# A change to a kernel

A Trainium2 kernel in raw Bass. Each change is traced through the code before it is run; then its result is given, and at the end why.

## The inputs

From the reference program:

~~~python
kernel_name = 'mk_vit_tower_d1_tok_img768_r4_bcff3e'
~~~

The reference program's inputs, by name, type and shape:

~~~text
x: float32 [128, 3, 224, 224]
L0_tok_ln1_g: float32 [768]
L0_tok_ln1_b: float32 [768]
L0_tok_W: float32 [768, 192]
L0_tok_b: float32 [192]
L0_tok_ln2_g: float32 [192]
L0_tok_ln2_b: float32 [192]
L0_attn_w_attn: float32 [192, 576]
L0_attn_b_attn: float32 [576]
L0_attn_w_proj: float32 [192, 192]
L0_attn_b_proj: float32 [192]
L0_attn_rel_emb: float32 [511, 16]
L0_ffn_g1: float32 [192]
L0_ffn_b1: float32 [192]
L0_ffn_g2: float32 [192]
L0_ffn_b2: float32 [192]
L0_ffn_Wr: float32 [192]
L0_ffn_br: float32 []
L0_ffn_Wq: float32 [192, 192]
L0_ffn_bq: float32 [192]
L0_ffn_Wk: float32 [192, 192]
L0_ffn_bk: float32 [192]
L0_ffn_Wv: float32 [192, 192]
L0_ffn_bv: float32 [192]
L0_ffn_Wo: float32 [192, 192]
L0_ffn_bo: float32 [192]
L0_ffn_Wm: float32 [192, 192]
L0_ffn_bm: float32 [192]
L0_ffn_W1: float32 [192, 768]
L0_ffn_bf1: float32 [768]
L0_ffn_W2: float32 [768, 192]
L0_ffn_bf2: float32 [192]
~~~

## The kernel

This version passes the check below. Parts that the changes do not touch are left out, as marked.

~~~python
from contextlib import ExitStack
import concourse.bass as bass
from concourse import mybir
F32 = mybir.dt.float32
F32R = mybir.dt.float32r
BF16 = mybir.dt.bfloat16
ALU = mybir.AluOpType
ACT = mybir.ActivationFunctionType
AX = mybir.AxisListType
B, C, IMG = 128, 3, 224
PS = 16
GR = IMG // PS
T = GR * GR
# ... lines 14 to 26 left out
NG = 3
QSCALE = DH ** -0.5
TOPZ = 16.635532
RING = dict(S0=0, S1=1, S2=2, S3=3, S4=0, S5=1, S6=2, S7=3, S8=0, A0=1, A1=2, B0=3, A2=0, A3=1,
            B1=2, A4=3, A5=0, B2=1)
# ... lines 32 to 34 left out
PT_ACT = ("A1", "B0", "B1", "A4", "A5", "B2")
PAIRS = ((0, 0), (0, 1), (1, 0), (2, 2), (2, 3))
SEMS = dict(
    x_in=len(XROWS) * 16, out_done=16, kz_in=8 * 16, q_in=2 * 16,
    tok_mm=1, sqs_mm=1, zT_mm=1, score_mm=1, mrow_mm=1, usum_mm=1, kk_mm=1, vv_mm=1, aT_mm=1, kq_mm=1, v_mm=1,
# ... lines 40 to 42 left out
    tok_var=1, tok_y=1, y_stat=1, y_norm=1, h1_stat=1, a_sb=1, aTs_sb=1, kqlo_sb=1,
# ... lines 44 to 46 left out
    sq_sb=1, aT_sb=1, kqhi_sb=1, v_sb=1, probs=9, pT_act=len(PT_ACT), yhi_sb=2,
# ... lines 48 to 55 left out
def build(nc, ins, out):
    W = dict(ins)
    with ExitStack() as ctx:
        ctx.enter_context(nc.allow_non_contiguous_dma(reason="small weights, once"))
        def sb(name, shape, dt=F32):
            return ctx.enter_context(nc.sbuf_tensor(name, shape, dt))
        sem = {name: ctx.enter_context(nc.semaphore(name)) for name in SEMS}
        one = {name: ctx.enter_context(nc.semaphore(name)) for name in
               ("w_in", "w_in_act", "consts_made", "zeroed", "w_scaled", "w_sums", "w_ready", "p1_zeroed", "tok_in", "tok_in_act",
                "tok_scaled", "stores_zeroed", "tok_sums", "tok_ready")}
        banks = ctx.enter_context(nc.psum_tensor("banks", [128, 8 * 512], F32))
        bank = [banks[:, 512 * i:512 * i + 512] for i in range(8)]
# ... lines 68 to 74 left out
        lo_rows = sb("lo_rows", [128, 1])
# ... lines 76 to 124 left out
        h1 = sb("h1", [HT, 2, D])
        h1b = sb("h1b", [HT, 2, D])
        bn_a = sb("bn_a", [HT, 2, 6])
        mv_a = sb("mv_a", [HT, 2, 2])
        ve3 = sb("ve3", [HT, 2])
        rstd3 = sb("rstd3", [HT, 2])
        a_row = sb("a_row", [HT, 2, D])
        aT = sb("aT", [128, 3, T], F32R)
        probs2 = sb("probs2_", [128, NG, T])
        kq = sb("kq", [128, 2, NG, T], F32R)
        qparts = sb("qparts", [128, NG, T], F32R)
        table_out = sb("table_out", [1, 1])
        kz = sb("kz", [128, 4, 2, NG, T], F32R)
        v_sb = sb("v_sb", [128, 2, NH, 32])
        negmax = sb("negmax", [HT, NG, 2, 4])
        den = sb("den", [HT, NG, 2, 4])
        rden = sb("rden", [HT, NG, 2, 4])
        p0 = sb("p0", [128, NH, HT])
        p1 = sb("p1", [128, NH, T])
# ... lines 144 to 150 stand in the diff
        mv_f = sb("mv_f", [HT, 2, 2])
        vef = sb("vef", [HT, 2, 2])
        rstdf = sb("rstdf", [HT, 2])
        rstd0 = sb("rstd0", [HT, 2])
        eps0 = sb("eps0", [HT, 2])
        f0 = sb("f0", [HT, 2, D])
        z0 = sb("z0", [HT, 2, D])
        nTs = sb("nTs", [128, 3, T], F32R)
        zclip = sb("zclip", [HT, T])
        limits = sb("limits", [HT, 2])
        nbr = sb("nbr", [HT, 1])
        zi = sb("zi", [HT, 2])
        scratch = sb("scratch", [128, 4 * T])
        scr = scratch[:].rearrange("p (a t) -> p a t", a=4)
        rank = sb("rank", [HT, 2])
        keep = sb("keep", [HT, 2])
        sel = sb("sel", [HT, 2, SELP])
        ez = sb("ez", [HT, 2])
        ez1 = sb("ez1", [HT, 2])
# ... lines 170 to 234 left out
        def after(name, image, j=None):
            k = SEMS[name]
            return image * k + (k if j is None else j)
        def all_before(name, image):
            return image * SEMS[name]
        def steps(eng, step):
# ... lines 241 to 243 left out
            with eng.Fori(1, B - 3) as k:
                step(k, k + 1, k + 2, k + 3, True, True, True, True, True)
            step(B - 3, B - 2, B - 1, B, False, True, True, True, True)
            step(B - 2, B - 1, B, B + 1, False, False, True, True, True)
            step(B - 1, B, B + 1, B + 2, False, False, False, True, True)
        def evacuation(name):
            act = name in PT_ACT
            return ("pT_act" if act else "pT_dve",
                    sum((o in PT_ACT) == act for o in PT[:PT.index(name) + 1]))
# ... lines 253 to 322 left out
        def _(sp):
            load_x(sp, 0)
            for dst, src in tok_by_sp:
                sp.dma_start(dst, src).then_inc(one["tok_in"], 16)
            sp.wait_ge(one["zeroed"], 1)
            for dst, src in by_sp:
                sp.dma_start(dst, src).then_inc(one["w_in"], 16)
            def prefetch(j, image):
                sp.wait_ge(sem["tok_mm"], after("tok_mm", j))
                sp.wait_ge(sem["sq_sb"], after("sq_sb", j))
                load_x(sp, image)
            def store(j):
                sp.wait_ge(sem["out_sb"], after("out_sb", j))
                sp.dma_start(out[j].rearrange("(t p) d -> p t d", p=HT),
                             out_row[:]).then_inc(sem["out_done"], 16)
            def place_keys(n):
                sp.wait_ge(sem["kqlo_sb"], after("kqlo_sb", n))
                for s in range(4):
                    for r in range(2):
                        at = 64 * r + DH * s
                        sp.dma_start(kz[at:at + DH, s].bitcast(F32),
                                     kq[DH * s:DH * s + DH].bitcast(F32)).then_inc(
                                         sem["kz_in"], 16)
                for part in range(2):
# ... lines 347 to 363 stand in the diff
        def _(gp):
            for t in (bv, out_row, p0, fwq, fwo):
                gp.memset(t[:], 0.0)
            gp.drain().then_inc(one["zeroed"], 1)
            gp.memset(ident[:], 0.0)
            gp.memset(identh[:], 0.0)
            gp.memset(tri[:], 0.0)
            gp.memset(tie[:], 1e-37)
            gp.memset(mrow[:], 1.0)
            gp.memset(slot_of[:], 1.0)
            gp.memset(stack32[:], 0.0)
            gp.memset(same_dim, 0.0)
            gp.memset(ones[:], 1.0)
            gp.memset(epsc[:], EPS)
            gp.memset(nhalf[:], -0.5)
            gp.memset(eps0[:], EPS * EPS / (1.0 + EPS))
            gp.memset(kk[:], 0.0)
            gp.drain()
            gp.memset(tokw[:], 1.0)
# ... lines 383 to 386 left out
            def select(t, op, fill, base, mult, pattern):
                gp.affine_select(out=t, in_=t, compare_op=op, fill=fill, base=base,
                                 pattern=pattern, channel_multiplier=mult)
# ... lines 390 to 404 left out
            gp.drain().then_inc(one["consts_made"], 1)
# ... lines 406 to 416 left out
            gp.drain().then_inc(one["stores_zeroed"], 1)
            gp.wait_ge(one["w_ready"], 1)
# ... lines 419 to 424 left out
            def step(k, m, n, l, head, front, back, tail, again):
# ... lines 426 to 429 left out
                def normalised(u):
# ... lines 431 to 434 left out
                    gp.tensor_tensor(
                        heads, heads,
                        rden[:, g, t, s0:s0 + sn].unsqueeze(2).broadcast_to([HT, sn, w]),
                        ALU.mult).then_inc(sem["pnorm_sb"], 1)
                if head:
# ... lines 440 to 442 left out
                    gp.tensor_tensor(xv[96:128, :, 4:6], xv[32:64, :, 6:8],
                                     ones[32:64, 0:1].unsqueeze(1).broadcast_to([32, T, 2]),
                                     ALU.mult)
                    gp.drain().then_inc(sem["xlast_sb"], 1)
                if head:
# ... lines 448 to 471 left out
                if head:
                    gp.wait_ge(sem["tok_var"], after("tok_var", l))
                    rstd(var1[:], ve1[:], rstd1[:], "tok_rstd")
                if back:
                    gp.wait_ge(sem["rden2_sb"], after("rden2_sb", m))
                    gp.tensor_tensor(probs2[:], probs2[:],
                                     rden2[:].unsqueeze(2).broadcast_to([128, NG, T]),
                                     ALU.mult).then_inc(sem["pn2_sb"], 1)
                if front:
                    normalised(6)
                if head:
# ... lines 483 to 488 left out
                if head:
                    gp.wait_ge(sem["y_norm"], after("y_norm", l))
                    gp.tensor_tensor(y_row[:], y_row[:], both(ln2g), ALU.mult)
                    gp.drain()
                    gp.tensor_tensor(h1[:], y_row[:], both(ln2b), ALU.add).then_inc(sem["h1_sb"], 1)
                if head:
# ... lines 495 to 517 left out
        def _(pe):
            mm = pe.matmul
            pe.wait_ge(one["tok_in"], 16 * len(tok_by_sp))
            pe.wait_ge(one["tok_in_act"], 16 * len(tok_by_act))
            pe.wait_ge(one["consts_made"], 1)
            pe.wait_ge(one["tok_scaled"], 1)
# ... lines 524 to 529 left out
            last.then_inc(one["tok_sums"], 1)
            pe.wait_ge(one["w_in"], 16 * len(by_sp))
            pe.wait_ge(one["w_in_act"], 16 * len(by_act))
            pe.wait_ge(one["w_scaled"], 1)
# ... lines 534 to 555 left out
            last.then_inc(one["w_sums"], 1)
            pe.wait_ge(one["tok_ready"], 1)
            def rows_to_cols(b, src, name):
                for chunk, (lo, hi) in enumerate(KC):
                    for t in range(2):
                        c0 = chunk * T + t * HT
                        last = pe.transpose(bank[b][0:hi - lo, c0:c0 + HT], src[:, t, lo:hi],
                                            ident[0:HT, 0:HT])
                last.then_inc(sem[name], 1)
            def cols_to_rows(b, src, w, name):
                for t in range(2):
                    for i, (p, wpart) in enumerate(PAIRS):
                        last = mm(bank[b][0:HT, t * D:(t + 1) * D],
                                  src[:, p, HT * t:HT * t + HT], w[:, wpart],
                                  start=i == 0, stop=i == len(PAIRS) - 1)
                last.then_inc(sem[name], 1)
            def cols_to_cols(o, src, w, lo, hi):
                for i, (p, wpart) in enumerate(PAIRS):
                    last = mm(o, w[:, wpart, lo:hi], src[:, p], start=i == 0,
                              stop=i == len(PAIRS) - 1)
                return last
            def step(k, m, n, l, head, front, back, tail, again):
                def routed_cols():
# ... lines 579 to 585 stand in the diff
                            mm(o, split["wkq"][:, wpart, at], aT[:, p], start=i == 0, stop=False)
                        last = mm(o, add_w[:, at], rel_ones[:], start=False, stop=True)
                    last.then_inc(sem["kq_mm"], 1)
                def values():
                    if again:
                        pe.wait_ge(sem["gelu_sb"], all_before("gelu_sb", k))
                    pe.wait_ge(sem["aTs_sb"], after("aTs_sb", n))
                    cols_to_rows(6, aT, split["wv"], "v_mm")
                def scores(u, b):
                    g, t, slots, w = s_unit(u)
                    o = bank[b][0:HT, 0:w * len(slots)]
                    masked = o.rearrange("p (s w) -> p s w", w=w)[:, :, w - HT:w]
                    mm(masked, identh[:], tri[:].unsqueeze(1).broadcast_to(
                        [HT, len(slots), HT]), start=True, stop=False, skip_group_check=True)
                    for part in range(2):
                        last = mm(o, qparts[:, g, HT * t:HT * t + HT],
                                  kz[:, slots[0]:slots[-1] + 1, part, g, 0:w], start=False,
                                  stop=part == 1, skip_group_check=True)
                    last.then_inc(sem["s_mm"], 1)
# ... lines 605 to 631 left out
                def bank_free(name):
# ... lines 633 to 639 left out
                    elif o[0] in "AB":
                        engine, count = evacuation(o)
# ... lines 642 to 727 left out
                def weighted_sum():
                    pe.wait_ge(sem["mrow_sb"], after("mrow_sb", m))
                    pe.wait_ge(sem["sig_sb"], after("sig_sb", m))
                    for t in range(2):
                        last = mm(bank[4][0:HT, 0:D + 1], sig[:, t:t + 1].broadcast_to([HT, HT]),
                                  mrow[:, t], start=t == 0, stop=t == 1)
                    last.then_inc(sem["usum_mm"], 1)
                def attn_out():
                    pe.wait_ge(sem["ctxT_sb"], after("ctxT_sb", m))
                    for chunk in range(2):
                        last = mm(bank[4][0:66, 0:D], ctxT[:, chunk], fwo[:, chunk],
                                  start=chunk == 0, stop=chunk == 1)
                    last.then_inc(sem["ao_mm"], 1)
                def scatter():
                    pe.wait_ge(sem["ao_sb"], after("ao_sb", m))
                    for t in range(2):
                        for part in range(2):
                            last = mm(bank[5][0:HT, t * D:(t + 1) * D],
                                      selT[:, HT * t:HT * t + HT], ao[:, part],
# ... lines 747 to 753 stand in the diff
                        for g in groups:
                            for s in range(4):
                                mm(out_of[g][32 * s:32 * s + 32], v_sb[:, 0, 4 * g + s],
                                   pT0[:, 4 * g + s], start=g != 1, stop=False,
                                   skip_group_check=True)
                        for g in groups:
                            if g == 0:
                                pe.wait_ge(sem["pT_act"], after("pT_act", n))
                            for s in range(4):
                                last = mm(out_of[g][32 * s:32 * s + 32, HT:T],
                                          v_sb[:, 1, 4 * g + s], pT1[:, 4 * g + s],
                                          start=False, stop=True, skip_group_check=True)
                        last.then_inc(sem["y_mm"], 1)
                def projection():
                    for t in range(2):
                        for g in range(NG):
                            if t == 0 and g != 1:
                                pe.wait_ge(sem["yparts_sb"], after("yparts_sb", n, g // 2 + 1))
                            for part in range(2):
                                last = mm(bank[0][0:HT, t * D:(t + 1) * D],
                                          yparts[:, g, HT * t:HT * t + HT], wps[:, part, g],
# ... lines 775 to 777 left out
                def mlp_cols():
# ... lines 779 to 781 left out
                    rows_to_cols(7, z3, "z3_T")
                def up(j):
                    if j == 0:
                        pe.wait_ge(sem["z3Ts_sb"], after("z3Ts_sb", k))
                    if j == 1:
                        if front:
                            pe.wait_ge(sem["v_sb"], after("v_sb", n))
                        if head:
                            pe.wait_ge(sem["tok_y"], after("tok_y", l))
                    if j == 2:
                        pe.wait_ge(sem["gelu_sb"], after("gelu_sb", k, 2))
                    for f in (2 * j, 2 * j + 1):
                        last = cols_to_cols(bank[(7, 6, 6)[j]][:, T * (f % 2):T * (f % 2) + T],
                                            z3Ts, split["w1"], 128 * f, 128 * f + 128)
                    last.then_inc(sem["up_mm"], 1)
                def down(j):
                    pe.wait_ge(sem["gparts_sb"], after("gparts_sb", k, j + 1))
                    for f in (2 * j, 2 * j + 1):
                        for t in range(2):
                            for i, (part, wpart) in enumerate(((0, 0), (0, 1), (1, 0))):
                                last = mm(bank[7][0:HT, t * D:(t + 1) * D],
                                          gparts[:, part, f, HT * t:HT * t + HT], w2[:, wpart, f],
                                          start=f == 0 and t == 0 and i == 0,
                                          stop=f == F // 128 - 1 and i == 2, skip_group_check=True)
                    if j == 2:
# ... lines 807 to 815 stand in the diff
                if back:
                    score()
                    keys2()
                if tail:
                    mlp_cols()
                if back:
                    values2()
                    mixing_rows()
                    gather()
                if front:
                    causal("S0")
                    causal("S1")
                    causal("S2")
                if back:
                    qsel()
                    weighted_sum()
                if front:
                    causal("S3")
                    causal("S4")
                if head:
# ... lines 836 to 839 left out
                if head:
# ... lines 841 to 846 left out
                if head:
# ... lines 848 to 858 left out
                if front:
                    causal("A2")
                    causal("A3")
                    causal("B1")
                if back:
                    context2()
                if front:
                    causal("A4")
                if tail:
                    up(1)
                if front:
                    causal("A5")
                    causal("B2")
                if back:
                    attn_out()
                if tail:
                    up(2)
                if front:
                    attention()
                if tail:
                    down(0)
                if head:
                    attention_cols()
                if front:
                    projection()
                if back:
                    scatter()
# ... lines 886 to 891 stand in the diff
        @block.vector
        def _(ve):
            ve.wait_ge(one["tok_in"], 16 * len(tok_by_sp))
            ve.wait_ge(one["tok_in_act"], 16 * len(tok_by_act))
            ve.wait_ge(one["consts_made"], 1)
            for q in range(QX):
                ve.tensor_scalar(tokw[0:KX, q, 0:D], tokraw[:, q], tok_g[:, q:q + 1], None, ALU.mult)
            ve.tensor_copy(tok_brep[:], tok_bb[:].unsqueeze(2).broadcast_to([KX, QX, HT]))
            ve.drain().then_inc(one["tok_scaled"], 1)
            ve.wait_ge(one["w_in"], 16 * len(by_sp))
            ve.wait_ge(one["w_in_act"], 16 * len(by_act))
            ve.tensor_copy(bvrep[:], bv[:].unsqueeze(2).broadcast_to([128, NG, HT]))
            ve.tensor_copy(raw["wr"][:], wr[:].unsqueeze(2).broadcast_to([128, 2, HT]))
            for chunk, (lo, hi) in enumerate(KC):
                ve.tensor_copy(b1rep[0:hi - lo, chunk],
                               b1[0:hi - lo, chunk:chunk + 1].broadcast_to([hi - lo, HT]))
            for t in (raw["wkq"][:, 0], raw["wkq"][:, 1], brow):
                ve.tensor_scalar(halves(t)[:, 1], halves(t)[:, 1], QSCALE, None, ALU.mult)
            for g in range(NG):
# ... lines 911 to 914 left out
            ve.drain().then_inc(one["w_scaled"], 1)
            ve.tensor_scalar(lo_rows[:], hi_half[:], 1.0, None, ALU.subtract)
# ... lines 917 to 932 left out
            ve.wait_ge(one["tok_sums"], 1)
            for q in range(QX):
                ve.scalar_tensor_tensor(tokw[0:KX, q, 0:D], bank[0][0:KX, 0:D], -1.0 / PD,
                                        tokw[0:KX, q, 0:D], ALU.mult, ALU.add)
            ve.tensor_tensor(tok_bias[:], bank[1][0:HT, 0:D], tok_brow[:], ALU.add)
            ve.drain().then_inc(one["tok_ready"], 1)
            ve.wait_ge(one["w_sums"], 1)
            ve.tensor_scalar(g1[:], g1[:], (1.0 + EPS) ** -0.5, None, ALU.mult)
            ve.drain()
            for name in folded:
                gain = g2 if name == "w1" else g1
                for chunk in range(2):
                    ve.tensor_scalar(raw[name][:, chunk], raw[name][:, chunk],
                                     gain[:, chunk:chunk + 1], None, ALU.mult)
            for chunk, (lo, hi) in enumerate(KC):
                size = hi - lo
                ve.tensor_scalar(fwq[0:size, chunk], fwq[0:size, chunk],
                                 g1[0:size, chunk:chunk + 1], None, ALU.mult)
# ... lines 951 to 957 left out
            ve.wait_ge(one["stores_zeroed"], 1)
# ... lines 959 to 965 left out
            ve.tensor_scalar(nbr[:], br[0:HT], -1.0, None, ALU.mult)
# ... lines 967 to 969 left out
            for chunk, (lo, hi) in enumerate(KC):
                size = hi - lo
                ve.tensor_scalar(fbqs[0:size, chunk:chunk + 1], fbq[0:size, chunk:chunk + 1], QSCALE,
                                 None, ALU.mult)
# ... lines 974 to 987 left out
            ve.drain().then_inc(one["w_ready"], 1)
# ... lines 989 to 991 left out
            ve.drain().then_inc(one["p1_zeroed"], 1)
# ... lines 993 to 995 left out
                ve.drain()
                for t in range(2):
                    last = ve.bn_aggr(mv[:, t], bn[:, t])
                last.then_inc(sem[name], 1)
            def normalise(dst, src, mv, r, name):
                for t in range(2):
                    last = ve.tensor_scalar(dst[:, t], src[:, t], mv[:, t, 0:1], r[:, t:t + 1],
                                            ALU.subtract, ALU.mult)
                last.then_inc(sem[name], 1)
            def both(t):
                return t[:].unsqueeze(1).broadcast_to([HT, 2, D])
            def rows(b):
                return bank[b][0:HT, 0:2 * D].rearrange("p (t d) -> p t d", t=2)
            def step(k, m, n, l, head, front, back, tail, again):
                def cols_lo(dst, b, made, image, name):
                    ve.wait_ge(sem[made], after(made, image))
                    ve.tensor_tensor(dst[:, 1], bank[b][:, 0:T], dst[:, 0].bitcast(F32),
                                     ALU.subtract)
                    ve.tensor_tensor(dst[64:128, 2], bank[b][0:64, T:2 * T],
# ... lines 1015 to 1025 stand in the diff
                    ve.wait_ge(sem["s_mm"], after("s_mm", n, k + 1))
                    g, t, slots, w = s_unit(k)
                    ve.tensor_reduce(
                        negmax[:, g, t, slots[0]:slots[-1] + 1],
                        bank[RING[f"S{k}"]][0:HT, 0:w * len(slots)].rearrange(
                            "p (s w) -> p s w", w=w),
                        AX.X, ALU.max, negate=True).then_inc(sem["rowmax"], 1)
                def transposed(name):
                    ve.wait_ge(sem["p_T"], after("p_T", n, PT.index(name) + 1))
                    ve.tensor_copy(pt_dst(name[0], int(name[1:])),
                                   bank[RING[name]][0:HT, 0:4 * HT]).then_inc(sem["pT_dve"], 1)
                def inverse_sums(u):
                    g, t, slots, w = s_unit(u)
                    at = slice(slots[0], slots[-1] + 1)
                    ve.wait_ge(sem["probs"], after("probs", n, u + 1))
                    ve.reciprocal(rden[:, g, t, at], den[:, g, t, at]).then_inc(
                        sem["rden_sb"], 1)
                tok_bank = TOK_BANK
                tok = bank[tok_bank][0:HT, 0:2 * (D + 1)].rearrange("p (t d) -> p t d", t=2)
                def patch_variance():
                    ve.wait_ge(sem["tok_mm"], after("tok_mm", l))
                    ve.wait_ge(sem["sqs_mm"], after("sqs_mm", l))
                    ve.tensor_scalar(mean1[:], tok[:, :, D], 1.0 / PD, None, ALU.mult)
                    ve.drain()
                    ve.tensor_tensor(msq1[:], mean1[:], mean1[:], ALU.mult)
                    ve.drain()
                    ve.scalar_tensor_tensor(var1[:], bank[tok_bank][0:HT, 2 * D + 2:2 * D + 4],
                                            1.0 / PD, msq1[:], ALU.mult,
                                            ALU.subtract).then_inc(sem["tok_var"], 1)
                def embedding():
                    ve.wait_ge(sem["tok_rstd"], after("tok_rstd", l))
                    for t in range(2):
                        last = ve.scalar_tensor_tensor(y_row[:, t], tok[:, t, 0:D],
                                                       rstd1[:, t:t + 1], tok_bias[:], ALU.mult,
# ... lines 1060 to 1069 left out
                def attention_input():
                    ve.wait_ge(sem["h1_rstd"], after("h1_rstd", l))
                    normalise(a_row, h1, mv_a, rstd3, "a_sb")
                def routing_scores():
# ... lines 1074 to 1077 left out
                    for t in range(2):
                        last = ve.tensor_tensor_reduce(
                            scr[0:HT, t, 0:HT], zclip[:, HT * t:HT * t + HT], ident[0:HT, 0:HT],
                            1.0, 0.0, ALU.mult, ALU.add, zi[:, t:t + 1])
# ... lines 1082 to 1103 left out
                def kept_rows():
                    ve.drain()
                    ve.wait_ge(sem["f0_sb"], after("f0_sb", m))
                    for t in range(2):
                        ve.scalar_tensor_tensor(f1[:, t], mrow[:, t, 0:D], keep[:, t:t + 1],
                                                f0[:, t], ALU.mult, ALU.add)
                def mix():
# ... lines 1111 to 1115 left out
                    ve.scalar_tensor_tensor(wkeep[:], sig[:], rss[:], keep[:], ALU.mult, ALU.mult)
                    ve.drain()
                    for t in range(2):
                        last = ve.scalar_tensor_tensor(f1[:, t], bank[4][0:HT, 0:D],
                                                       wkeep[:, t:t + 1], f1[:, t], ALU.mult,
                                                       ALU.add)
                    last.then_inc(sem["mixed_sb"], 1)
                def q_blocks():
                    ve.wait_ge(sem["qs_sb"], after("qs_sb", m))
                    ve.tensor_tensor(qb0[:], qs[:, 0:1].broadcast_to([128, 8, SELP]),
                                     slot_of[:].unsqueeze(2).broadcast_to([128, 8, SELP]),
                                     ALU.mult)
                    ve.tensor_tensor(qb1[0:64], qs[0:64, 1:2].broadcast_to([64, 4, SELP]),
                                     slot_of[0:64, 0:4].unsqueeze(2).broadcast_to([64, 4, SELP]),
                                     ALU.mult).then_inc(sem["qb_sb"], 1)
# ... lines 1131 to 1140 left out
                def context2():
                    ve.wait_ge(sem["ctx_mm"], after("ctx_mm", m))
                    for chunk, (lo, hi) in enumerate(KC):
                        size = hi - lo
                        ve.scalar_tensor_tensor(
# ... lines 1146 to 1149 left out
                            ALU.mult)
# ... lines 1151 to 1156 left out
                            ALU.add)
                    last.then_inc(sem["ctxT_sb"], 1)
                def attn_out():
                    ve.wait_ge(sem["ao_mm"], after("ao_mm", m))
                    ve.tensor_copy(ao[0:SELP, 0], bank[4][0:SELP, 0:D])
                    ve.drain()
                    ve.tensor_tensor(ao[0:SELP, 1], bank[4][0:SELP, 0:D],
                                     ao[0:SELP, 0].bitcast(F32),
                                     ALU.subtract).then_inc(sem["ao_sb"], 1)
                def merge():
                    ve.wait_ge(sem["scat_mm"], after("scat_mm", m))
                    if tail:
                        ve.wait_ge(sem["res_sb"], all_before("res_sb", m))
                    ve.tensor_tensor(h3[:], rows(5), f1[:], ALU.add).then_inc(sem["h3_sb"], 1)
                    ve.drain()
                    stats(h3, bn_3, mv_3, "h3_stat")
                def attention():
                    for i, (g0, gn) in enumerate(((0, 2), (2, 1))):
                        ve.wait_ge(sem["yhi_sb"], after("yhi_sb", n, i + 1))
# ... lines 1176 to 1182 stand in the diff
                    normalise(z3, h3, mv_3, rstd5, "z3_sb")
                def mlp_cols_lo():
                    cols_lo(z3Ts, 7, "z3T_sb", k, "z3Ts_sb")
                def gelu_parts(j):
                    ve.wait_ge(sem["gelu_sb"], after("gelu_sb", k, j + 1))
                    at = slice(2 * j, 2 * j + 2)
                    ve.tensor_copy(gparts[:, 0, at], gT[:, j % 2])
                    ve.drain()
                    ve.tensor_tensor(gparts[:, 1, at], gT[:, j % 2], gparts[:, 0, at].bitcast(F32),
                                     ALU.subtract).then_inc(sem["gparts_sb"], 1)
                def residual():
                    ve.wait_ge(sem["proj_mm"], after("proj_mm", n))
                    ve.wait_ge(sem["h1b_sb"], after("h1b_sb", n))
                    if back:
                        ve.wait_ge(sem["h2b_sb"], all_before("h2b_sb", n))
                    ve.tensor_tensor(h2[:], rows(0), h1b[:], ALU.add).then_inc(sem["h2_sb"], 1)
                    ve.drain()
                    stats(h2, bn_f, mv_f, "h2_stat")
                def routed_input():
                    ve.wait_ge(sem["h2_rstd"], after("h2_rstd", n))
                    normalise(z0, h2, mv_f, rstd0, "z0_sb")
                    ve.wait_ge(sem["f_rstd"], after("f_rstd", n))
                    ve.scalar_tensor_tensor(shift[:], mv_f[:, :, 0], -1.0, rstdf[:], ALU.mult,
                                            ALU.mult).then_inc(sem["shift_sb"], 1)
                def output():
                    ve.wait_ge(sem["down_mm"], after("down_mm", k))
                    ve.wait_ge(sem["res_sb"], after("res_sb", k))
# ... lines 1210 to 1217 stand in the diff
                    sigmoid()
                    rank_tokens()
                if back:
                    mixing_rows()
                if front:
                    maxima(0)
                    maxima(1)
                    maxima(2)
                if back:
                    kept_rows()
                if front:
                    maxima(3)
                if back:
                    q_blocks()
                if front:
                    inverse_sums(0)
                    inverse_sums(1)
                    maxima(4)
                if back:
# ... lines 1237 to 1251 left out
                if head:
# ... lines 1253 to 1258 left out
                if head:
# ... lines 1260 to 1265 left out
                    transposed("A3")
                if head:
                    embedding_normalised()
                if back:
                    context2()
                if tail:
                    gelu_parts(0)
                if head:
                    h1_stats()
                if tail:
                    gelu_parts(1)
                if back:
                    attn_out()
                if head:
                    attention_input()
                if front:
                    attention()
                if tail:
                    gelu_parts(2)
                if front:
                    residual()
                if head:
                    attention_cols_lo()
                if back:
                    merge()
                if front:
                    routed_input()
                if tail:
# ... lines 1294 to 1299 stand in the diff
        def _(sc):
            for dst, src in tok_by_act:
                sc.dma_start(dst, src).then_inc(one["tok_in_act"], 16)
            sc.wait_ge(one["zeroed"], 1)
            for dst, src in by_act:
                sc.dma_start(dst, src).then_inc(one["w_in_act"], 16)
            def affine_cols(dst, b, name, scale, bias, width=T):
                for chunk, (lo, hi) in enumerate(KC):
                    size = hi - lo
                    last = sc.activation(
                        dst[0:size, chunk], bank[b][0:size, chunk * width:(chunk + 1) * width],
                        ACT.Identity, bias=bias[0:size, chunk:chunk + 1],
                        scale=scale)
                if name:
                    last.then_inc(sem[name], 1)
            def step(k, m, n, l, head, front, back, tail, again):
                def cols_hi(dst, b, made, image, name):
                    sc.wait_ge(sem[made], after(made, image))
# ... lines 1318 to 1328 stand in the diff
                def squares():
                    sc.wait_ge(sem["xlast_sb"], after("xlast_sb", l))
                    if front:
                        sc.wait_ge(sem["sqsum_sb"], all_before("sqsum_sb", l))
                    xv = x_sb[0:KX].rearrange("p h (w q) -> p (h w) q", q=PS)
                    sc.activation(x_sq[:], xv[:, :, 0:QX], ACT.Square).then_inc(sem["sq_sb"], 1)
                def values():
                    sc.wait_ge(sem["v_mm"], after("v_mm", n))
                    sc.copy(v_sb[0:HT].rearrange("p t h (r e) -> p (t h) r e", e=DH),
                            bank[6][0:HT, 0:2 * D].rearrange("p (h e) -> p h e", e=DH).unsqueeze(
                                2).broadcast_to([HT, 2 * NH, 2, DH])
                            ).then_inc(sem["v_sb"], 1)
                def softmax(k):
                    sc.wait_ge(sem["rowmax"], after("rowmax", n, k + 1))
                    b = RING[f"S{k}"]
                    g, t, slots, w = s_unit(k)
                    for i, s in enumerate(slots):
                        sc.activation((p1 if t else p0)[0:HT, 4 * g + s],
                                      bank[b][0:HT, w * i:w * i + w],
                                      ACT.Exp, bias=negmax[:, g, t, s:s + 1],
                                      accum_out=den[:, g, t, s:s + 1])
                    sc.drain().then_inc(sem["probs"], 1)
                def transposed(name):
                    sc.wait_ge(sem["p_T"], after("p_T", n, PT.index(name) + 1))
                    sc.copy(pt_dst(name[0], int(name[1:])),
                            bank[RING[name]][0:HT, 0:4 * HT]).then_inc(sem["pT_act"], 1)
# ... lines 1355 to 1368 left out
                        sc.copy(nsel[0:hi - lo, chunk],
                                bank[5][0:hi - lo, chunk * SELP:(chunk + 1) * SELP])
                    sc.copy(selT[0:NSEL], bank[5][0:NSEL, 64:64 + T]).then_inc(sem["nsel_sb"], 1)
                def queries2():
                    sc.wait_ge(sem["qsel_mm"], after("qsel_mm", m))
                    affine_cols(qs, 5, "qs_sb", QSCALE, fbqs, SELP)
                def softmax2():
                    sc.wait_ge(sem["max2"], after("max2", m))
                    for g in range(NG):
                        src = bank[4][:, T * g:T * g + T] if g < 2 else bank[5][:, 0:T]
                        sc.activation(probs2[:, g], src, ACT.Exp, bias=negmax2[:, g:g + 1],
                                      accum_out=den2[:, g:g + 1])
                    sc.drain().then_inc(sem["probs2"], 1)
                def transposed2():
                    sc.wait_ge(sem["p2_T"], after("p2_T", m))
                    for t in range(2):
                        last = sc.copy(p2T[:, t], bank[4 + t][0:HT, 0:NG * 128])
                    last.then_inc(sem["p2T_sb"], 1)
                def attention():
# ... lines 1388 to 1394 stand in the diff
                    sc.wait_ge(sem["h2_sb"], after("h2_sb", n))
                    sc.wait_ge(sem["shift_sb"], after("shift_sb", n))
                    for t in range(2):
                        last = sc.activation(f0[:, t], h2[:, t], ACT.Identity,
                                             bias=shift[:, t:t + 1], scale=rstdf[:, t:t + 1])
                    last.then_inc(sem["f0_sb"], 1)
                def gelu(j):
                    sc.wait_ge(sem["up_mm"], after("up_mm", k, j + 1))
                    if j == 2:
                        sc.wait_ge(sem["gparts_sb"], after("gparts_sb", k, 1))
                    for i in range(2):
                        f = 2 * j + i
# ... lines 1407 to 1414 stand in the diff
                    values()
                    load_table(ACT.Exp)
                if back:
                    exp_scores()
                    keys2()
                    values2()
                if head:
                    squares()
                if tail:
                    mlp_cols_hi()
                if back:
                    gathered()
                if front:
                    softmax(0)
                if back:
                    queries2()
                if front:
                    softmax(1)
                    softmax(2)
# ... lines 1434 to 1441 left out
                    softmax(8)
                    transposed("A1")
                if back:
                    transposed2()
                if front:
                    transposed("B0")
                if tail:
                    load_table(ACT.Gelu)
                    gelu(0)
                if front:
                    transposed("B1")
                if tail:
                    gelu(1)
                if front:
                    transposed("A4")
                    transposed("A5")
                    transposed("B2")
                    attention()
                if tail:
                    gelu(2)
                if head:
# ... lines 1463 to 1468 stand in the diff
            sc.wait_ge(one["stores_zeroed"], 1)
            steps(sc, step)
def kernel(**inputs):
    import numpy as _np
    import concourse.bacc as _bacc
    from concourse import mybir as _mybir
    from concourse.bass_utils import run_bass_kernel_spmd as _run
    nc = _bacc.Bacc("TRN2", target_bir_lowering=False, num_devices=1)
    arrays, args = {}, {}
    for name, a in inputs.items():
        a = _np.ascontiguousarray(a)
        if a.ndim == 0:
            a = a.reshape(1)
        arrays[f"in_{name}"] = a
        args[name] = nc.dram_tensor(f"in_{name}", a.shape, _mybir.dt.from_np(a.dtype),
                                    kind="ExternalInput").ap()
    y = nc.dram_tensor("out_0", (B, T, D), _mybir.dt.float32, kind="ExternalOutput").ap()
    build(nc, args, y)
    r = _run(nc, [arrays], core_ids=[0])
    return r.results[0]["out_0"]
~~~

## The check

Each version is built for the chip and then run in the instruction-level simulator with its race detector on. The run must end, and the outputs must be finite and agree with the reference within bounds. A version can fail by a data race, a semaphore race, a deadlock, NaN or inf, wrong values, a read of memory that it has not written, or a refusal by the build. The simulator fills memory that was never written with NaN and refuses most reads of bytes that still belong to an earlier tile. The race detector takes semaphore waits and drains, with what follows from them, as order. Queue order serves between TensorE's matmuls and transposes, except in the row-tile case below; on another engine it does not order a compute instruction's write after an earlier compute instruction's read, whatever the distance. It also counts as data races, when nothing orders them, two engines on one PSUM bank and 32-partition quadrant, reads included; two matmuls from different row tiles of one tiling mode into one bank and quadrant; and two Pool instructions in which different Q7 cores both read or both write the same 16 partitions, the cores being counted from each operand's start partition. A wait on an engine's compute instruction covers its earlier compute instructions. Most reads of SBUF or PSUM bytes last written under another tensor's name are refused, padding included.

## Change 1, to the kernel above

~~~diff
--- before.py
+++ after.py
@@ -144,7 +144,7 @@
         pT0 = sb("pT0", [128, NH, T])
         pT1 = sb("pT1", [128, NH, HT])
         yhi = sb("yhi", [128, NG, T], F32R)
-        yparts = qparts
+        yparts = sb("yparts", [128, NG, T], F32R)
         h2 = sb("h2", [HT, 2, D])
         h2b = sb("h2b", [HT, 2, D])
         bn_f = sb("bn_f", [HT, 2, 6])
@@ -347,17 +347,19 @@
                     sp.dma_start(qparts[64 * part:64 * part + 64].bitcast(F32),
                                  kq[64:128, part].bitcast(F32)).then_inc(sem["q_in"], 16)
             prefetch(0, 1)
+            sp.wait_ge(one["stores_zeroed"], 1)
             place_keys(0)
             prefetch(1, 2)
             place_keys(1)
             prefetch(2, 3)
+            place_keys(2)
             with sp.Fori(0, B - 4) as j:
-                place_keys(j + 2)
                 prefetch(j + 3, j + 4)
+                place_keys(j + 3)
                 store(j)
             for j in range(B - 4, B):
-                if j < B - 2:
-                    place_keys(j + 2)
+                if j < B - 3:
+                    place_keys(j + 3)
                 store(j)
             sp.wait_ge(sem["out_done"], 16 * B)
         @block.gpsimd
@@ -579,7 +581,11 @@
                     pe.wait_ge(sem["z0_sb"], after("z0_sb", m))
                     rows_to_cols(4, z0, "zT_mm")
                 def keys():
-                    pe.wait_ge(sem["aTs_sb"], after("aTs_sb", n))
+                    if front:
+                        pe.wait_ge(sem["pT_act"], after("pT_act", n, evacuation("A4")[1]))
+                    else:
+                        pe.wait_ge(one["w_ready"], 1)
+                    pe.wait_ge(sem["aTs_sb"], after("aTs_sb", l))
                     for g in range(NG):
                         o, at = grouped(2)[:, g], slice(128 * g, 128 * g + 128)
                         for i, (p, wpart) in enumerate(PAIRS):
@@ -747,7 +753,7 @@
                                       start=part == 0, stop=part == 1)
                     last.then_inc(sem["scat_mm"], 1)
                 def attention():
-                    out_of = [bank[2 + g // 2][:, (g % 2) * T:(g % 2) * T + T] for g in range(NG)]
+                    out_of = [bank[g // 2][:, (g % 2) * T:(g % 2) * T + T] for g in range(NG)]
                     pe.wait_ge(sem["pT_dve"], after("pT_dve", n))
                     pe.wait_ge(sem["pT_act"], after("pT_act", n, SEMS["pT_act"] - 1))
                     for groups in ((0, 1), (2,)):
@@ -807,9 +813,10 @@
                         last.then_inc(sem["down_mm"], 1)
                 def attention_cols():
                     pe.wait_ge(sem["a_sb"], after("a_sb", l))
-                    rows_to_cols(1, a_row, "aT_mm")
-                if front:
-                    keys()
+                    if front:
+                        pe.wait_ge(sem["pT_act"], after("pT_act", n, evacuation("B1")[1]))
+                    rows_to_cols(2, a_row, "aT_mm")
+                if front:
                     values()
                 if back:
                     routed_cols()
@@ -886,6 +893,8 @@
                 if tail:
                     down(1)
                     down(2)
+                if head:
+                    keys()
             step(-3, -2, -1, 0, True, False, False, False, False)
             pe.wait_ge(one["w_ready"], 1)
             steps(pe, step)
@@ -1015,11 +1024,11 @@
                                      dst[0:64, 2].bitcast(F32),
                                      ALU.subtract).then_inc(sem[name], 1)
                 def attention_cols_lo():
-                    cols_lo(aT, 1, "aT_sb", l, "aTs_sb")
+                    cols_lo(aT, 2, "aT_sb", l, "aTs_sb")
                 def routed_cols_lo():
                     cols_lo(nTs, 4, "nT_sb", m, "nTs_sb")
                 def keys():
-                    ve.wait_ge(sem["kqhi_sb"], after("kqhi_sb", n))
+                    ve.wait_ge(sem["kqhi_sb"], after("kqhi_sb", l))
                     ve.tensor_tensor(kq[:, 1], grouped(2), kq[:, 0].bitcast(F32),
                                      ALU.subtract).then_inc(sem["kqlo_sb"], 1)
                 def maxima(k):
@@ -1176,7 +1185,7 @@
                         ve.scalar_tensor_tensor(
                             yparts[:, g0:g0 + gn].rearrange("p g t -> p (g t)"),
                             yhi[:, g0:g0 + gn].rearrange("p g t -> p (g t)").bitcast(F32),
-                            lo_rows[:], bank[2 + i][:, 0:gn * T], ALU.mult,
+                            lo_rows[:], bank[i][:, 0:gn * T], ALU.mult,
                             ALU.add).then_inc(sem["yparts_sb"], 1)
                 def mlp_input():
                     ve.wait_ge(sem["h3_rstd"], after("h3_rstd", m))
@@ -1210,8 +1219,6 @@
                     if again:
                         ve.wait_ge(sem["out_done"], all_before("out_done", k))
                     ve.tensor_tensor(out_row[:], rows(7), res[:], ALU.add).then_inc(sem["out_sb"], 1)
-                if front:
-                    keys()
                 if back:
                     routed_cols_lo()
                     routing_scores()
@@ -1294,6 +1301,8 @@
                     output()
                 if back:
                     mlp_input()
+                if head:
+                    keys()
             step(-3, -2, -1, 0, True, False, False, False, False)
             steps(ve, step)
         @block.scalar
@@ -1318,11 +1327,11 @@
                     sc.copy(dst[:, 0], bank[b][:, 0:T])
                     sc.copy(dst[0:64, 2], bank[b][0:64, T:2 * T]).then_inc(sem[name], 1)
                 def attention_cols_hi():
-                    cols_hi(aT, 1, "aT_mm", l, "aT_sb")
+                    cols_hi(aT, 2, "aT_mm", l, "aT_sb")
                 def routed_cols_hi():
                     cols_hi(nTs, 4, "zT_mm", m, "nT_sb")
                 def keys():
-                    sc.wait_ge(sem["kq_mm"], after("kq_mm", n))
+                    sc.wait_ge(sem["kq_mm"], after("kq_mm", l))
                     sc.copy(kq[:, 0], grouped(2)).then_inc(sem["kqhi_sb"], 1)
                 def load_table(function):
                     sc.activation(table_out[:], ones[0:1, 0:1], function)
@@ -1388,7 +1397,7 @@
                     for i, (g0, gn) in enumerate(((0, 2), (2, 1))):
                         sc.wait_ge(sem["y_mm"], after("y_mm", n, i + 1))
                         sc.copy(yhi[:, g0:g0 + gn].rearrange("p g t -> p (g t)"),
-                                bank[2 + i][:, 0:gn * T]).then_inc(sem["yhi_sb"], 1)
+                                bank[i][:, 0:gn * T]).then_inc(sem["yhi_sb"], 1)
                 def mlp_cols_hi():
                     cols_hi(z3Ts, 7, "z3_T", k, "z3T_sb")
                 def block_input():
@@ -1407,8 +1416,6 @@
                         last = sc.activation(gT[:, j % 2, i], bank[(7, 6, 6)[j]][:, T * i:T * i + T],
                                              ACT.Gelu, bias=bf1[:, f:f + 1])
                     last.then_inc(sem["gelu_sb"], 1)
-                if front:
-                    keys()
                 if back:
                     routed_cols_hi()
                 if front:
@@ -1463,6 +1470,8 @@
                     attention_cols_hi()
                 if front:
                     block_input()
+                if head:
+                    keys()
             sc.wait_ge(one["w_ready"], 1)
             step(-3, -2, -1, 0, True, False, False, False, False)
             sc.wait_ge(one["p1_zeroed"], 1)
~~~

### Trace

1. The hunks, in order.
   - `yparts` becomes its own `[128, NG, T]` F32R buffer instead of an alias of `qparts`.
   - SP waits `stores_zeroed` and reorders `place_keys`, `prefetch` and `store`.
   - PE `keys()` works on image l. It waits `pT_act` through A4 (or `w_ready`), then `aTs_sb(l)`.
   - PE `attention` outputs move from banks 2/3 to 0/1.
   - PE `attention_cols` moves from bank 1 to bank 2, with a `pT_act` wait through B1. `keys()` leaves the front of the step.
   - PE `keys()` runs at the end of the step under `head`.
   - DVE: `attention_cols_lo` uses bank 2, `keys` waits `kqhi_sb(l)`, and `attention` reads `bank[i]`. `keys` moves to the end.
   - ACT: the same moves, for `attention_cols_hi`, `keys`, `attention` and the call place.

2. Indices. Keys for image 0 used to run at the start of the step with n=0. They now run at the end of the previous step, `step(-3, -2, -1, 0, True, ...)`, where l=0. In the middle, step k makes keys of k+3 at its end, and step k+1 has n=k+3-1+1-... That sum is corrected: step k+1 has n=(k+1)+2=k+3, the image just made. The last head step is k=B-4 with l=B-1, so every image 0..B-1 has one `kq_mm`, one `kqhi_sb` and one `kqlo_sb`, in order. On each queue the call has only crossed a step boundary.

3. SP counts. `place_keys` runs for 0, 1, 2. The loop j=0..B-5 then gives 3..B-2, and the tail's j=B-4 gives B-1, since `j < B - 3` holds only there. Stores run 0..B-5 and then B-4..B-1. Prefetch loads 1, 2, 3 and then 4..B-1. All are complete.

4. Can SP block the others? `place_keys(j+3)` now precedes `store(j)`. It needs `kqlo_sb(j+3)`, at the end of DVE's step j. DVE's `output()` in that step waits `all_before("out_done", k)`, which is store j-1, issued in the previous SP trip. For j=1, store 0 is issued after `place_keys(3)`, whose `kqlo_sb(3)` comes at the end of step 0. No cycle. `prefetch(j+3, j+4)` needs only `tok_mm` and `sq_sb` of step j's head.

5. End-of-step waits among engines.
   - PE `keys` waits `aTs_sb(l)`. DVE produces it in `attention_cols_lo`, after `residual`, which needs `proj_mm`; `projection` is earlier on PE.
   - That also needs `aT_sb(l)` from ACT, behind `gelu(2)`, whose `up_mm` comes from `up(2)`, earlier on PE, and whose `gparts_sb` wait is for the first part only.
   - ACT `block_input` waits `shift_sb(n)` from `routed_input`, which precedes DVE `keys`. ACT `keys` then waits `kq_mm(l)`, and DVE `keys` waits `kqhi_sb(l)`.
   - DVE `output` before it needs `down_mm`, earlier on PE than `keys`.
   
   The visible graph is acyclic.

6. Prologue. PE `keys` in step -3 waits `w_ready`, set by DVE before its `step` and needing `w_sums`, which PE sends before its step. DVE also needs `stores_zeroed`, which Pool sends before its own `w_ready` wait. PE's bank 2 write for image 0 follows `a_sb(0)`. That wait covers all earlier DVE setup reads, so leftover setup sums in banks 2/3 are not overwritten early. ACT shows no setup read of PSUM.

7. Attention into bank 0: is it free? `RING` gives bank 0 to S0, S4, S8, A2, A5. A5 is the last user and is copied by ACT. `attention` waits all of `pT_dve` (A2) and `SEMS["pT_act"] - 1` = 5 of 6. PE's last calls are A4, A5, B2, and ACT copies in that order, so five covers A5. `out_of[0]` and `out_of[1]` both have `g // 2` = 0, so groups (0,1) touch bank 0 only.

8. Bank 1, whose last user is B2, the sixth ACT copy. Only group 2 writes it. Before that, the second loop over groups (0,1) waits the full `after("pT_act", n)` at `g == 0`. Bank 1 is free then.

9. Written bits. Group 0 starts with `start=True` in each 32-partition strip, clearing the bank's bits there; group 1 follows with `start=g != 1` false and overwrites its own columns, then adds. The Trainium skill's PSUM page describes exactly that clearing by bank and quadrant. Group 2 starts its own bank. The values are the same as in banks 2/3.

10. Projection also writes bank 0, over attention's groups 0 and 1. This is the new overlap. The first matmul is t=0, g=0 and waits `after("yparts_sb", n, 1)`. That DVE instruction reads `bank[0]` itself and waited `yhi_sb` 1, so the ACT read is also finished. The remaining reads for i=1 are in bank 1, and g=2 waits `yparts_sb` 2. No collision, and no partial result is lost.

11. Bank 1 in the next step: both readers are covered by PE's wait on `yparts_sb` 2 in `projection`, ahead of S1. Bank 0 still holds the projection for `residual`, as before; the `bank_free` lines for S0 are left out. With back work, `routed_cols` waits `z0_sb(m)` beforehand, which follows the residual read.

12. Bank 2 for `attention_cols`: its users are S2, S6, A1, B1. The wait through B1 covers the last copy, and PE could write B1 only after A1 was freed. Bank 3's users end with B0 and A4, and `keys` waits A4. `keys` overwrites the transposed columns in bank 2 only after `aTs_sb(l)`, a DVE read that itself followed ACT's `aT_sb(l)`. In the next step the scores need kz, so `kz_in(n)` must follow `kqlo_sb(n)`, which ends both reads of banks 2/3. The exact wait lines before S0 are left out. Whether `keys2` or `values2` touch those banks is also left out; they sat just behind `keys` on the queue in the old order too.

13. kq, kz and qparts. ACT rewrites kq after `kq_mm(l)`. TensorE matmuls complete in program order, as the Trainium skill's TensorE page states, so that signal covers scores(n), which needed the DMAs of kq(n) to have landed. `place_keys(l)` follows `kqlo_sb(l)`, so kz and qparts are written after scores(n) read them. The `kz_in` increments of l likewise come after PE's use of image n, so no wait is met by a later image's count. Zero fills: SP's `stores_zeroed` wait plus `kqlo_sb(0)` cover both Pool's and DVE's setup.

14. aT. `values()` in the next step reads aT(n). ACT overwrites aT only after `aT_mm` of the following image, queued behind those matmuls.

15. The new `yparts`. DVE writes all 128 partitions for g 0..1 and then 2, before `projection` reads. All 128 PSUM rows were written by four strips of 32. Rewriting it for n+1 needs `yhi_sb`, hence `y_mm(n+1)`, behind projection(n). Formerly q and y shared the buffer, but no reader wants one through the other's name. It adds 3·196·4 = 2352 bytes per partition; the total cannot be formed.

16. Operands. Two-input DVE reads still have one PSUM tensor (`bank[i]` beside SBUF `yhi`). Bank 2 takes 392 of 512 columns. Engines and shapes are otherwise unchanged.

17. Weighing. No printed fault remains. The riskiest new access is projection's write into bank 0 over live attention output; `pe.wait_ge(sem["yparts_sb"], after("yparts_sb", n, g // 2 + 1))` closes it. Residual risk lies in the unseen `bank_free` lines and the unseen SBUF total. The forecast is a pass.

Verdict before the run: it passes the check (chance of passing: 86 in 100).

### Result

The version passed the check.

## Why change 1 passed

A near version deadlocked:

~~~text
DeadlockException: Deadlock detected!
simulate(): machine quiescent with 43 timeline(s) still parked — deadlock:
  core 0 I-145: parked on SemWait { wait: SyncWait { sync_type: semaphore, id: 136, ant_name: Some("kqlo_sb"), wait_mode: sem_ge_imm, wait_value: Some(2), wait_reg: None }, receive_overhead_ns: 0 }
  core 0 I-2806: parked on SemWait { wait: SyncWait { sync_type: semaphore, id: 118, ant_name: Some("proj_mm"), wait_mode: sem_ge_imm, wait_value: Some(1), wait_reg: None }, receive_overhead_ns: 11 }
[cut]
~~~

From that version to this one:

~~~diff
--- before.py
+++ after.py
@@ -887,6 +887,4 @@
                 if head:
                     attention_cols()
-                if head:
-                    keys()
                 if front:
                     projection()
@@ -896,4 +894,6 @@
                     down(1)
                     down(2)
+                if head:
+                    keys()
             step(-3, -2, -1, 0, True, False, False, False, False)
             pe.wait_ge(one["w_ready"], 1)
@@ -1294,6 +1294,4 @@
                 if head:
                     attention_cols_lo()
-                if head:
-                    keys()
                 if back:
                     merge()
@@ -1304,4 +1302,6 @@
                 if back:
                     mlp_input()
+                if head:
+                    keys()
             step(-3, -2, -1, 0, True, False, False, False, False)
             steps(ve, step)
@@ -1469,8 +1469,8 @@
                 if head:
                     attention_cols_hi()
+                if front:
+                    block_input()
                 if head:
                     keys()
-                if front:
-                    block_input()
             sc.wait_ge(one["w_ready"], 1)
             step(-3, -2, -1, 0, True, False, False, False, False)
~~~

The most fragile place is the order of PE's `keys()` and `projection()` in one step. `keys()` now waits `pe.wait_ge(sem["aTs_sb"], after("aTs_sb", l))`. DVE raises that count in `attention_cols_lo()`, queued behind `residual()`, which waits `ve.wait_ge(sem["proj_mm"], after("proj_mm", n))`. PE raises `proj_mm` only in `projection()`. The passing version calls `keys()` after `projection()`, `scatter()` and the last `down` calls, so the chain runs forward.

The near version called PE's `keys()` between `attention_cols()` and `projection()`. PE then needs `aTs_sb` of image 1, DVE needs `proj_mm` of image 0, and PE cannot reach the matmuls that raise it. The message shows this: I-2806 is parked on `proj_mm` at 1, and I-145 on `kqlo_sb` at 2, SP's wait in `place_keys(1)`. The prologue has no `front`, so image 0's keys do not meet the cycle. PE's own parked wait is in the cut part, so its identity is likely, not shown. The deciding rule comes from the code: each engine's queue is in order, and the waits form a cycle. The moves on DVE and ACT do not make this cycle; whether they are needed was not run.

On a chip. No chip run of this version is shown, and a pass in the simulator leaves that open.

The trace in hindsight. The forecast was right. Step 5 decided it: it puts `aTs_sb(l)` "after `residual`, which needs `proj_mm`" and notes that "`projection` is earlier on PE". That is exactly the order the near version broke. Recounting SP's images, the `RING` users of banks 0 to 3, the five ACT copies that cover A5, 392 columns and 2352 bytes confirms them. Step 17 ranked the bank 0 overwrite as riskiest; it is closed as stated, but the near run shows the queue order was at least as delicate. Steps 6, 11, 12 and 15 leaned on left-out setup, `bank_free`, `kz_in` wait and space lines; for the check, the pass settles those doubts.

To carry over. When a block is moved to an earlier pipeline step and now waits for a later image, follow its wait back through the producer's queue. Every wait ahead of the producer that depends on the waiting engine must be met by something that engine issues before the moved block.
